# Routed graph layer, then adjacency-biased multi-head attention with layer norms

A Trainium2 kernel in raw Bass, and a series of changes to it. Each change is traced through the code, then its result is given.

The kernel handles 16 batches of 512 rows in two layers: a graph layer whose weights a router picks, then attention over 16 heads with a residual and layer norms. The attention loop runs 16 steps a batch; a step takes one tile of 128 rows and four heads. The tensor queue issues score products ahead into `s_bank`, transposes `prob` into `t_bank`, multiplies `probT` by `v`, and fits twelve dense products per live slot into one of two `dense_bank` buffers. The vector queue adds the adjacency bias and takes row maxima, the scalar queue runs the exponentials and copies transposed blocks to `probT`, and the remaining queues handle loads, packing, softmax weights and stores. Only counted semaphores order the queues against each other, so each wait encodes how many earlier increments must have happened.

## The inputs

The reference program's inputs, by name, type and shape:

~~~text
x: float32 [16, 512, 512]
adj: float32 [16, 512, 512]
L0_gnn_router_w: float32 [512, 4]
L0_gnn_router_b: float32 [4]
L0_gnn_expert_w: float32 [4, 512, 512]
L0_gnn_bn_gamma: float32 [4, 512]
L0_gnn_bn_beta: float32 [4, 512]
L1_gnn_Wq: float32 [512, 512]
L1_gnn_Wk: float32 [512, 512]
L1_gnn_Wv: float32 [512, 512]
L1_gnn_Wo: float32 [512, 512]
~~~

## The kernel

This version passes the check below. Parts that the changes do not touch are left out, as marked.

~~~python
from contextlib import ExitStack
import concourse.bass as bass
from concourse import mybir
P = 128
ALU = mybir.AluOpType
ACT = mybir.ActivationFunctionType
AX = mybir.AxisListType
F32 = mybir.dt.float32
F32R = mybir.dt.float32r
U32 = mybir.dt.uint32
B, N, H = 16, 512, 512
NT = N // P
E = 4
HEADS, HD = 16, 32
G = HEADS // NT
J = 4
STEPS = G * NT
EPS = 1e-5
LOWEST = -3.0e38
QSCALE = float(H) ** -0.5 / 2.0
PARTS = ((0, 0), (0, 1), (1, 0))
SLOTS = ([("k", 2, 0)]
         + [("o", 0, -1), ("o", 1, -1), ("o", 2, -1), ("q", 2, 0), ("o", 3, -1), ("k", 3, 0), ("q", 3, 0)]
         + [("v", 0, 1), ("v", 1, 1), ("v", 2, 1), ("k", 0, 1), ("q", 0, 1), ("v", 3, 1), ("k", 1, 1), ("q", 1, 1)])
AHEAD = STEPS // 2
O_STEPS = {s: i for s, (kind, i, _) in enumerate(SLOTS) if kind == "o"}
O_ADDED = {s + 1: i for s, i in O_STEPS.items()}
O_NORMED = {s + 2: i for s, i in O_STEPS.items()}
X_LOADS = {2: 0, 4: 1, 5: 2, 6: 3}
Y_STEPS = {5: 0, 6: 1, 7: 2, 8: 3}
RELU_STEPS = {1: (0,), 2: (1, 2), 3: (3,)}
Y_NORMED = {s + 1: i for s, i in Y_STEPS.items()}
XT_EARLY, XT_MIDDLE = {8: 0, 9: 1}, {9: 2, 10: 3}
OT_STEPS = {0: 3, 6: 0, 8: 1, 12: 2}
ACT_COPIES_3 = (3, 4, 5, 6)
def copies_act(b, s, n=0):
    return (3 * STEPS + len(ACT_COPIES_3)) * b + 3 * s + sum(x < s for x in ACT_COPIES_3) + n
def copies_dve(b, s):
    return (STEPS - len(ACT_COPIES_3)) * b + s - sum(x < s for x in ACT_COPIES_3)
def x1_tile(b, t):
    return (NT * (2 * b - 2) + t) % (NT + 1)
def residual_tile(b, t):
    return (NT * (2 * b + 1) + t) % (NT + 1)
def need(eng, sem, count):
    if not isinstance(count, int) or count > 0:
        eng.wait_ge(sem, count)
def f32(ap):
    return ap.bitcast(F32)
def gnn_program(nc, x, adj, adj_t, router_wt, router_b, expert_w, bn_gamma, bn_beta, WqT, WkT, WvT, WoT, out):
    outT_dram = nc.dram_tensor("outT_spill", [B, H, N], F32).ap()
    x1_dram = nc.dram_tensor("x1_spill", [B, N, H], F32).ap()
    def rows(dram, b):
        return dram[bass.ds(b, 1)].rearrange("o (t p) n -> p (o t) n", p=P)
    def row_tile(dram, b, t):
        return dram[bass.ds(b, 1), t * P:(t + 1) * P, :].rearrange("o p n -> p (o n)")
    with ExitStack() as ctx:
        sems = {}
        def sem(name):
            sems[name] = ctx.enter_context(nc.semaphore(name))
            return sems[name]
        def sb(stack, name, shape, dt=F32):
            return stack.enter_context(nc.sbuf_tensor(name, shape, dt))
        bank = [ctx.enter_context(nc.psum_tensor(f"bank{i}", [P, 512], F32)) for i in range(8)]
# ... lines 64 to 181 left out
        s_ps = sem("s_ps")
        s_max = sem("s_max")
        neg_done = sem("neg_done")
        exp_done = sem("exp_done")
        p_ps = sem("p_ps")
        pT_act = sem("pT_act")
        pT_dve = sem("pT_dve")
# ... lines 189 to 211 left out
        def by_block(ps):
            return ps[:, :].rearrange("p (h n) -> p h n", n=P)
# ... lines 214 to 219 left out
        def wait_apart(eng, sem, count):
            if isinstance(count, int):
                need(eng, sem, count)
            else:
                count = eng.to_reg(count)
                eng.wait_ge(ident_zero, 1)
                eng.wait_ge(sem, count)
        def layer0_over(eng):
            eng.wait_ge(outT_ps, NT * B)
            eng.wait_ge(outT_sb, NT * B)
            eng.wait_ge(outT_kept, B)
            eng.wait_ge(outT_spilled, 16 * B)
        def iterations(body):
            for b in range(B):
                body(b, b % 2, b == 0, b == B - 1)
        def is_live(slot, first, last):
            rel = SLOTS[slot][2]
            return not (rel < 0 and first) and not (rel > 0 and last)
        block = ctx.enter_context(nc.Block())
        @block.sync
        def _(sp):
            def load0(b):
                wait_apart(sp, x_lo, b)
                wait_apart(sp, x_added, 3 * b)
                sp.dma_start(x_raw[:, :, :], rows(x, b)).then_inc(x_in, 16)
                wait_apart(sp, adjT_lo, b)
                sp.dma_start(adj_raw[:, :, :], rows(adj_t, b)).then_inc(adj_in, 16)
            def spill_outT(b):
                wait_apart(sp, outT_sb, NT * b + NT)
                sp.dma_start(rows(outT_dram, b), outT[:, :, :]).then_inc(outT_spilled, 16)
# ... lines 250 to 265 left out
            def load_adj(b, t, reused):
                if reused:
                    wait_apart(sp, s_max, 64 * (b - 1) + J * (12 + t) + J)
                sp.dma_start(adj_sb[:, t, :], row_tile(adj, b, t)).then_inc(adj1_in[t], 16)
            def load_yT(b, par):
                wait_apart(sp, pv_ps, 8 * (b - 1))
                sp.dma_start(v[:, par, :, :], rows(outT_dram, b)).then_inc(yT_in, 16)
            def pack(m, b, g):
                ring = g % 2
                wait_apart(sp, s_ps, 64 * b + 16 * (g - 1))
                dst = kp if m == "k" else qp
                for half, split in ((0, stage_hi[m]), (1, stage_lo[m])):
                    wait_apart(sp, split, NT * b + g + 1)
                    for part in ((half, half + 2) if m == "k" else (2 * half, 2 * half + 1)):
                        sp.dma_start(f32(dst[part * HD:(part + 1) * HD, ring, :, :]).rearrange("p j n -> p (j n)"),
                                     f32(stage[m][half][:, :])).then_inc(packed[m], 16)
            def spill_x1(b):
                wait_apart(sp, x1_done, NT * b + NT)
                for t in range(NT):
                    sp.dma_start(row_tile(x1_dram, b, t), z[:, x1_tile(b, t), :]).then_inc(x1_spilled, 16)
            def load_x1(b, last):
                sp.wait_ge(x1_spilled, 64 * (b + 1 if last else b + 2))
                sp.wait_ge(xT_ps, NT * (b + 1 if last else b + 2))
                for t in range(NT):
                    if t == 0 or last:
                        need(sp, out_stored[NT - 1 if t == 0 else t - 1], 16 * b)
                    sp.dma_start(z[:, residual_tile(b, t), :], row_tile(x1_dram, b, t)).then_inc(x1_back, 16)
            layer0_over(sp)
# ... lines 294 to 298 left out
            for g in range(2):
                pack("k", 0, g)
                pack("q", 0, g)
            def batch(b, par, first, last):
                if not last:
                    load_yT(b + 1, 1 - par)
                for s in range(STEPS):
                    kind, i, rel = SLOTS[s]
                    if kind in "kq" and is_live(s, first, last):
                        pack(kind, b + rel, i)
                    if s == 9 and not last:
# ... lines 310 to 318 left out
        def _(pool):
# ... lines 320 to 337 left out
            def layer_norm_rstd(which, b, t, mv_sem, eps_sem, rstd_sem):
                wait_apart(pool, mv_sem, NT * b + t + 1)
                nc.gpsimd.tensor_scalar(veps[:, which, t % 2, :], mv_ln[:, which, t % 2, 1:2], EPS, None,
                                        ALU.add).then_inc(eps_sem, 1)
                pool.wait_ge(eps_sem, NT * b + t + 1)
                nc.gpsimd.tensor_tensor(rstd[:, which, t % 2, :], veps[:, which, t % 2, :],
                                        minus_half[:, 0:1], ALU.pow).then_inc(rstd_sem, 1)
# ... lines 345 to 362 left out
            def store_out(b, t):
                wait_apart(pool, f_done, NT * b + t + 1)
                pool.dma_start(row_tile(out, b, t), z[:, residual_tile(b, t), :]).then_inc(out_stored[t], 16)
            def load_x(b, t, first):
                if t == 0:
                    pool.wait_ge(x1_spilled, 64 * b)
                    pool.wait_ge(xT_ps, NT * b)
                else:
                    need(pool, out_stored[t - 1], 16 * (b - 1))
                pool.dma_start(z[:, x1_tile(b, t), :], row_tile(x, b, t)).then_inc(x1_x_in[t], 16)
# ... lines 373 to 375 left out
            for t in range(NT):
                layer_norm_rstd(0, 0, t, y_mv, y_eps, y_rstd)
            def batch(b, par, first, last):
                for s in range(STEPS):
                    if s in X_LOADS and not last:
                        load_x(b + 1, X_LOADS[s], first)
                    if s % NT == 3:
                        softmax_weights(b, s // NT)
                    if s in O_ADDED and not first:
                        layer_norm_rstd(1, b - 1, O_ADDED[s], f_mv, f_eps, f_rstd)
                    if s in O_NORMED and not first:
                        store_out(b - 1, O_NORMED[s])
                    if s in Y_STEPS and not last:
                        layer_norm_rstd(0, b + 1, Y_STEPS[s], y_mv, y_eps, y_rstd)
# ... lines 390 to 395 left out
        def _(pe):
# ... lines 397 to 408 left out
            def out_tile(b, i):
                if i == 0:
                    pe.wait_ge(sel_lo, b + 1)
                if i < 2:
                    need(pe, outT_sb, NT * (b - 1) + 3 + i)
                else:
                    pe.wait_ge(outT_sb, NT * b + i - 1)
                ps = out_bank[i % 2]
# ... lines 417 to 423 left out
            def score_product(b):
                pe.wait_ge(scored, E * b + E)
                need(pe, route, 5 * b)
                mm(score_bank[0:1, 0:E], inv_n[:, :], score_part[:, :], start=True, stop=True).then_inc(score_ps, 1)
            pe.wait_ge(consts_made, 5 + E)
            z_tiles(0)
            def batch0(b):
                for i in range(NT):
                    out_tile(b, i)
                z_tiles(b + 1)
# ... lines 434 to 441 left out
            for i in range(NT):
                out_tile(B - 1, i)
            def y_rows(b, t, ps, par):
                pe.wait_ge(yT_relu, NT * b + NT)
                for kt in range(NT):
                    ins = nc.tensor.transpose(ps[:, kt * P:(kt + 1) * P],
                                              v[:, par, kt, t * P:(t + 1) * P], ident[:, :])
                ins.then_inc(y_ps, 1)
            def x1_transpose(b, t, ps):
                pe.wait_ge(x1_done, NT * b + t + 1)
                for ht in range(NT):
                    ins = nc.tensor.transpose(ps[:, ht * P:(ht + 1) * P],
                                              z[:, x1_tile(b, t), ht * P:(ht + 1) * P], ident[:, :])
                ins.then_inc(xT_ps, 1)
            def dense(kind, b, i, tiles, ps):
                if kind == "o" and i == 0:
                    pe.wait_ge(oT_lo, NT * b + tiles[-1] + 1)
                if kind == "v" and tiles[0] == 0:
                    pe.wait_ge(xT_lo, NT * b + i + 1)
                if kind == "k" and i == 0 and tiles[0] == 0:
                    pe.wait_ge(xT_lo, NT * b + NT)
                for t in tiles:
                    for n, (a, c) in enumerate(PARTS):
                        if kind in "kq":
                            w, m = wT[kind][a][:, t, i * P:(i + 1) * P], xT[c][:, t, :]
                        elif kind == "v":
                            w, m = xT[a][:, t, i * P:(i + 1) * P], wT["v"][c][:, t, :]
                        else:
                            w, m = oT[a][:, t, i * P:(i + 1) * P], wT["o"][c][:, t, :]
                        ins = mm(ps[:, :], w, m, start=(t == 0 and n == 0), stop=(t == NT - 1 and n == 2))
                if tiles[-1] == NT - 1:
                    ins.then_inc(dense_ps[kind], 1)
            def dense_product(kind, b, i, n, ps):
                t, (a, c) = n // 3, PARTS[n % 3]
                if kind == "o" and i == 0 and n % 3 == 0:
                    pe.wait_ge(oT_lo, NT * b + t + 1)
                if kind == "v" and n == 0:
                    pe.wait_ge(xT_lo, NT * b + i + 1)
                if kind == "k" and i == 0 and n == 0:
                    pe.wait_ge(xT_lo, NT * b + NT)
                if kind in "kq":
                    w, m = wT[kind][a][:, t, i * P:(i + 1) * P], xT[c][:, t, :]
                elif kind == "v":
                    w, m = xT[a][:, t, i * P:(i + 1) * P], wT["v"][c][:, t, :]
                else:
                    w, m = oT[a][:, t, i * P:(i + 1) * P], wT["o"][c][:, t, :]
                ins = mm(ps[:, :], w, m, start=(n == 0), stop=(n == 3 * NT - 1))
                if n == 3 * NT - 1:
                    ins.then_inc(dense_ps[kind], 1)
            def scores(b, s, heads):
                g, t = s // NT, s % NT
                if t == 0 and heads[0] == 0:
                    for m in "kq":
                        pe.wait_ge(packed[m], 64 * (NT * b + g + 1))
                for j in heads:
                    if j == 3:
                        pe.wait_ge(s_max, 64 * b + J * s + 1)
                    else:
                        need(pe, s_max, 64 * b + (J * s if j == 0 else J * (s - 1) + j + 1))
                    mm(s_bank[j][:, :], qp[:, g % 2, j, t * P:(t + 1) * P], kp[:, g % 2, j, :],
                       start=True, stop=True).then_inc(s_ps, 1)
            def weigh_v(b, s, par):
                g, t = s // NT, s % NT
                if s == 1:
                    pe.wait_ge(v_done, NT * b + NT)
                if t == 1:
                    need(pe, o_norm, G * b + g)
                pe.wait_ge(pT_act, copies_act(b, s + 1))
                pe.wait_ge(pT_dve, copies_dve(b, s + 1))
                for mt in range(NT):
                    for j in range(J):
                        c = (g * J + j) * HD
                        ins = mm(pv_bank[j * HD:(j + 1) * HD, (t - 1) * P:(t + 1) * P], v[:, par, mt, c:c + HD],
                                 probT[:, j, mt, :], start=(mt == 0), stop=(mt == NT - 1), skip_group_check=True)
                ins.then_inc(pv_ps, 1)
            def spread_recip(b, g):
                pe.wait_ge(wide_done, G * b + g + 1)
                for t in range(NT):
                    ins = nc.tensor.transpose(t_bank[0][:, t * P:(t + 1) * P],
                                              recip_wide[:, J * t:J * t + J, :].rearrange("p a d -> p (a d)"),
                                              ident[:, :])
                ins.then_inc(r_ps, 1)
            def prob_block(b, s, j, mt):
                if mt == 0:
                    pe.wait_ge(exp_done, 64 * b + J * s + j + 1)
                ins = nc.tensor.transpose(t_bank[j % 2][:, mt * P:(mt + 1) * P],
                                          prob[:, s % 2, j, mt * P:(mt + 1) * P], ident[:, :])
                if mt == NT - 1:
                    ins.then_inc(p_ps, 1)
            def t_bank_freed(n, b, s):
                if n == 0 or (s - 1) % STEPS in ACT_COPIES_3:
                    need(pe, pT_act, copies_act(b, s))
                else:
                    need(pe, pT_dve, copies_dve(b, s))
            pe.wait_ge(w_lo, 4)
# ... lines 537 to 540 left out
            for t in range(2):
                x1_transpose(0, t, first_xT_bank[t])
            for s in range(AHEAD, STEPS):
                kind, i, _ = SLOTS[s]
                if s in (AHEAD + 1, AHEAD + 2):
                    x1_transpose(0, s - AHEAD + 1, first_xT_bank[s - AHEAD + 1])
                if s == AHEAD:
                    pe.wait_ge(y_sum, 1)
                elif s == AHEAD + 1:
                    pe.wait_ge(xT_lo, 1)
                else:
                    pe.wait_ge(freed[SLOTS[s - 2][0]], SLOTS[s - 2][1] + 1)
                dense(kind, 0, i, range(NT), dense_bank[s % 2])
            scores(0, 0, (0, 1, 2))
            scores(0, 0, (3,))
            scores(0, 1, (0, 1, 2))
            def batch(b, par, first, last):
                reader = [(freed[SLOTS[s][0]], NT * b + SLOTS[s][1] + 1) for s in (STEPS - 2, STEPS - 1)]
                for s in range(STEPS):
                    kind, i, rel = SLOTS[s]
                    there = is_live(s, first, last)
                    other = (s + 1) % 2
                    group_end = s % NT == 0 and not (first and s == 0)
                    late = s in XT_EARLY and not last
                    def next_score(j, ahead):
                        if s + ahead < STEPS:
                            scores(b, s + ahead, (j,))
                        elif not last:
                            scores(b + 1, s + ahead - STEPS, (j,))
                    def project(first_product, count):
                        if there:
                            if first_product == 0:
                                pe.wait_ge(*reader[s % 2])
                            for n in range(first_product, first_product + count):
                                dense_product(kind, b + rel, i, n, dense_bank[s % 2])
                    def transpose_and_project(j, first_product):
                        for mt in range(NT):
                            prob_block(b, s, j, mt)
                            project(first_product + mt, 1)
                    def transpose_alone(j):
                        for mt in range(NT):
                            prob_block(b, s, j, mt)
                    if late:
                        pe.wait_ge(*reader[s % 2])
                        x1_transpose(b + 1, XT_EARLY[s], dense_bank[s % 2])
                        reader[s % 2] = (xT_lo, NT * (b + 1) + XT_EARLY[s] + 1)
                    even = s % 2 == 0
                    t_bank_freed(0, b, s)
                    if group_end:
                        spread_recip(b if s else b - 1, s // NT - 1 if s else G - 1)
                    if even and not late:
                        project(0, 4)
                    if last and s == STEPS - 1:
                        dense("o", b, 1, range(NT - 1), last_o_bank[1])
                    if even or late:
                        next_score(3, 1)
                    if s > 0 and even:
                        weigh_v(b, s - 1, par)
                    elif s == 0 and not first:
                        weigh_v(b - 1, STEPS - 1, 1 - par)
                    if group_end:
                        pe.wait_ge(r_sb, G * b + s // NT)
                    if late:
                        transpose_alone(0)
                    elif even:
                        transpose_and_project(0, 4)
                    else:
                        transpose_and_project(0, 0)
                        next_score(3, 1)
                    t_bank_freed(1, b, s)
                    if late:
                        transpose_alone(1)
                    elif even:
                        transpose_and_project(1, 8)
                    else:
                        transpose_and_project(1, 4)
                    if s in Y_STEPS and not last:
                        pe.wait_ge(*reader[other])
                        y_rows(b + 1, Y_STEPS[s], dense_bank[other], 1 - par)
                        reader[other] = (y_sum, NT * (b + 1) + Y_STEPS[s] + 1)
                    if s in XT_MIDDLE and not last:
                        pe.wait_ge(*reader[other])
                        x1_transpose(b + 1, XT_MIDDLE[s], dense_bank[other])
                        reader[other] = (xT_lo, NT * (b + 1) + XT_MIDDLE[s] + 1)
                    if last and s == STEPS - 2:
                        for n in range(2):
                            pe.wait_ge(*reader[n])
                        dense("o", b, 0, range(NT - 1), last_o_bank[0])
                    if last and s == STEPS - 1:
                        pe.wait_ge(s_max, 64 * B)
                        dense("o", b, 2, range(NT - 1), last_o_bank[2])
                    pe.wait_ge(pT_act, copies_act(b, s, 1))
                    if late:
                        transpose_and_project(2, 0)
                        project(4, 8)
                    elif even:
                        transpose_alone(2)
                    else:
                        transpose_and_project(2, 8)
                    pe.wait_ge(pT_act, copies_act(b, s, 2))
                    for mt in range(NT):
                        prob_block(b, s, 3, mt)
                        if mt < J - 1:
                            next_score(mt, 2)
                    if there:
                        reader[s % 2] = (freed[kind], NT * (b + rel) + i + 1)
            iterations(batch)
            pe.wait_ge(pT_act, copies_act(B, 0))
            spread_recip(B - 1, G - 1)
            weigh_v(B - 1, STEPS - 1, 1)
            dense("o", B - 1, 3, range(NT - 1), last_o_bank[3])
            for i in range(NT):
                dense("o", B - 1, i, (NT - 1,), last_o_bank[i])
        @block.scalar
        def _(act):
            def copy(dst, src, scale=1.0):
                return nc.scalar.activation(dst, src, ACT.Copy, scale=scale)
            def split_x(b):
                act.wait_ge(x_in, 16 * b + 16)
                need(act, z_ps, NT * b)
                copy(x_part[0][:, :, :], x_raw[:, :, :]).then_inc(x_hi, 1)
            def adjT_high(b):
                act.wait_ge(adj_in, 16 * b + 16)
                need(act, z_ps, NT * b)
                copy(adjT[0][:, :, :], adj_raw[:, :, :]).then_inc(adjT_hi, 1)
            def pick_expert(b):
                wait_apart(act, route, 5 * b + 4)
                no = act.value_load(index8[0:1, 0:1], min_val=0, max_val=E - 1)
                need(act, outT_ps, NT * b)
                copy(w_sel[0][:, :, :],
                     expert[:, bass.ds(no, 1), :, :].rearrange("p o t n -> p (o t) n")).then_inc(sel_hi, 1)
            def z_high(b, t):
                act.wait_ge(z_ps, NT * b + t + 1)
                need(act, outT_ps, NT * b)
                copy(zT[0][:, t, :], z_bank[t][:, :]).then_inc(z_hi, 1)
            def z_and_expert(b):
                z_high(b, 0)
                pick_expert(b)
                for t in range(1, NT):
                    z_high(b, t)
            def copy_outT(b, tiles=range(NT)):
                for t in tiles:
                    act.wait_ge(outT_ps, NT * b + t + 1)
                    if t == 0:
                        need(act, outT_spilled, 16 * b)
                        need(act, outT_st, NT * b)
                    copy(outT[:, t, :], out_bank[t % 2][:, :]).then_inc(outT_sb, 1)
            def weight_high(i):
                act.wait_ge(raw_in, 16 * i + 16)
                m = "kqvo"[i]
                copy(wT[m][0][:, :, :], w_raw[:, :, :], QSCALE if m == "q" else 1.0).then_inc(w_hi, 1)
            split_x(0)
            adjT_high(0)
# ... lines 694 to 699 left out
            def batch0(b):
                split_x(b + 1)
                adjT_high(b + 1)
                copy_outT(b)
                z_and_expert(b + 1)
# ... lines 705 to 711 left out
            layer0_over(act)
            def relu_yT(b, t, par):
                if t == 0:
                    act.wait_ge(yT_in, 16 * b + 16)
                nc.scalar.activation(v[:, par, t, :], v[:, par, t, :], ACT.Relu,
                                     bias=bn_bias[:, bass.ds(b, 1), t:t + 1].rearrange("p o c -> p (o c)"),
                                     scale=bn_scale[:, bass.ds(b, 1), t:t + 1].rearrange("p o c -> p (o c)")).then_inc(yT_relu, 1)
            def xT_high(b, t, ps):
                act.wait_ge(xT_ps, NT * b + t + 1)
                need(act, dense_ps["q"], NT * b)
                copy(xT[0][:, :, t * P:(t + 1) * P], by_block(ps)).then_inc(xT_hi, 1)
            def dense_out(s, b, par):
                kind, i, _ = SLOTS[s]
                ps = dense_bank[s % 2]
                act.wait_ge(dense_ps[kind], NT * b + i + 1)
                if kind == "v":
                    if i == 0:
                        act.wait_ge(y_ps, NT * b + NT)
                    copy(v[:, par, i, :], ps[:, :]).then_inc(v_done, 1)
                else:
                    need(act, packed[kind], 64 * (NT * b + i))
                    copy(stage[kind][0][:, :], ps[:, :]).then_inc(stage_hi[kind], 1)
            def exp(b, s, j):
                g, t = s // NT, s % NT
                if j == 0:
                    act.wait_ge(neg_done, 16 * b + s + 1)
                    if t == 0:
                        need(act, wide_done, G * b + g - 1)
                nc.scalar.activation(prob[:, s % 2, j, :], prob[:, s % 2, j, :], ACT.Exp, scale=2.0,
                                     bias=neg_max[:, s % 2, j:j + 1],
                                     accum_out=row_sum[:, g % 2, J * t + j:J * t + j + 1]).then_inc(exp_done, 1)
            def copy_probT(b, s, j):
                act.wait_ge(p_ps, 64 * b + J * s + j + 1)
                copy(probT[:, j, :, s % 2 * P:(s % 2 + 1) * P], by_block(t_bank[j % 2])).then_inc(pT_act, 1)
            def copy_recip(b, g):
                act.wait_ge(r_ps, G * b + g + 1)
                need(act, oT_lo, G * b + g)
                copy(recip[:, :], t_bank[0][:, :]).then_inc(r_sb, 1)
            def oT_high(b, g):
                act.wait_ge(o_norm, G * b + g + 1)
                if g == 0:
                    need(act, dense_ps["o"], NT * b)
                copy(oT[0][:, g, :], recip[:, :]).then_inc(oT_hi, 1)
# ... lines 755 to 757 left out
            for t in range(NT):
                xT_high(0, t, first_xT_bank[t])
            for s in range(AHEAD, STEPS):
                dense_out(s, 0, 0)
            for j in range(J):
                exp(0, 0, j)
            def batch(b, par, first, last):
                for s in range(STEPS):
                    nb, ns = (b, s + 1) if s + 1 < STEPS else (b + 1, 0)
                    ahead = not (last and ns == 0)
                    group_end = s % NT == 0 and not (first and s == 0)
                    gb, gg = (b, s // NT - 1) if s > 0 else (b - 1, G - 1)
                    if group_end:
                        copy_recip(gb, gg)
                    if s in XT_EARLY and not last:
                        xT_high(b + 1, XT_EARLY[s], xT_bank[XT_EARLY[s]])
                    copy_probT(b, s, 0)
                    copy_probT(b, s, 1)
                    if s in OT_STEPS and not (first and s == 0):
                        oT_high(b if s else b - 1, OT_STEPS[s])
                    if s in XT_MIDDLE and not last:
                        xT_high(b + 1, XT_MIDDLE[s], xT_bank[XT_MIDDLE[s]])
# ... lines 780 to 785 left out
                    kind, i, rel = SLOTS[s]
                    if kind != "o" and is_live(s, first, last):
                        dense_out(s, b + rel, 1 - par)
                    if ahead:
                        exp(nb, ns, 2)
                        exp(nb, ns, 3)
                    if s in RELU_STEPS and not last:
                        for t in RELU_STEPS[s]:
                            relu_yT(b + 1, t, 1 - par)
            iterations(batch)
            copy_recip(B - 1, G - 1)
            oT_high(B - 1, G - 1)
        @block.vector
        def _(dve):
            tt = nc.vector.tensor_tensor
            def low(dst, ps, hi):
                return tt(dst, ps, f32(hi), ALU.subtract)
            def sum_x(b):
                dve.wait_ge(x_in, 16 * b + 16)
                tt(x_sum[:, :], x_raw[:, 0, :], x_raw[:, 1, :], ALU.add).then_inc(x_added, 1)
                for t in (2, 3):
                    dve.wait_ge(x_added, 3 * b + t - 1)
                    tt(x_sum[:, :], x_sum[:, :], x_raw[:, t, :], ALU.add).then_inc(x_added, 1)
            def adjT_low(b):
                need(dve, z_ps, NT * b)
                dve.wait_ge(adjT_hi, b + 1)
                tt(adjT[1][:, :, :], adj_raw[:, :, :], f32(adjT[0][:, :, :]), ALU.subtract).then_inc(adjT_lo, 1)
            def x_low(b):
                need(dve, z_ps, NT * b)
                dve.wait_ge(x_hi, b + 1)
                tt(x_part[1][:, :, :], x_raw[:, :, :], f32(x_part[0][:, :, :]), ALU.subtract).then_inc(x_lo, 1)
            def score(b):
                need(dve, score_ps, b)
                need(dve, route, 5 * b)
                wait_apart(dve, x_added, 3 * b + 3)
                for e in range(E):
                    wait_apart(dve, scored, E * b + e - 1)
                    nc.vector.tensor_tensor_reduce(product_bank[e % 2][:, :], x_sum[:, :], rw[:, e, :], 1.0, 0.0, ALU.mult, ALU.add,
                                                   score_part[:, e:e + 1]).then_inc(scored, 1)
# ... lines 825 to 839 left out
            def sel_low(b):
                wait_apart(dve, route, 5 * b + 4)
                no = dve.value_load(index8[0:1, 0:1], min_val=0, max_val=E - 1)
                dve.wait_ge(sel_hi, b + 1)
                tt(w_sel[1][:, :, :], expert[:, bass.ds(no, 1), :, :].rearrange("p o t n -> p (o t) n"),
                   f32(w_sel[0][:, :, :]), ALU.subtract).then_inc(sel_lo, 1)
            def z_low(b, tiles=range(NT)):
                need(dve, outT_ps, NT * b)
                for t in tiles:
                    dve.wait_ge(z_hi, NT * b + t + 1)
                    low(zT[1][:, t, :], z_bank[t][:, :], zT[0][:, t, :]).then_inc(z_lo, 1)
            def out_stats(b, t):
                dve.wait_ge(outT_sb, NT * b + t + 1)
                nc.vector.bn_stats(st_bn[:, t, :], outT[:, t, :]).then_inc(outT_st, 1)
                wait_apart(dve, outT_st, NT * b + t + 1)
                if t == 0:
                    wait_apart(dve, outT_kept, b)
                nc.vector.bn_aggr(mv_now[:, t, :], st_bn[:, t, :]).then_inc(outT_mv, 1)
            def keep_stats(b):
                dve.wait_ge(outT_mv, NT * b + NT)
                nc.vector.tensor_copy(mv[:, bass.ds(b, 1), :].rearrange("p o c -> p (o c)"),
                                      mv_now[:, :, :].rearrange("p t c -> p (t c)")).then_inc(outT_kept, 1)
# ... lines 862 to 888 left out
            def weight_low(i):
                m = "kqvo"[i]
                dve.wait_ge(w_hi, i + 1)
                if m == "q":
                    ins = nc.vector.scalar_tensor_tensor(out=wT[m][1][:, :, :], in0=w_raw[:, :, :], scalar=QSCALE,
                                                         in1=f32(wT[m][0][:, :, :]), op0=ALU.mult, op1=ALU.subtract)
                else:
                    ins = tt(wT[m][1][:, :, :], w_raw[:, :, :], f32(wT[m][0][:, :, :]), ALU.subtract)
                ins.then_inc(w_lo, 1)
# ... lines 898 to 904 left out
            def link(ins):
                chain[0] += 1
                ins.then_inc(bn_chain, 1)
                dve.wait_ge(bn_chain, chain[0])
# ... lines 909 to 946 left out
            dve.wait_ge(bn_chain, chain[0])
            nc.vector.memset(veps[:, :, :, :], 1.0).then_inc(bn_ready, 1)
            layer0_over(dve)
            def norm_stats(which, b, t, sum_sem, st_sem, mv_sem, rstd_sem):
                dve.wait_ge(sum_sem, NT * b + t + 1)
                tile = (residual_tile if which else x1_tile)(b, t)
                nc.vector.bn_stats(st_ln[:, which, t % 2, :], z[:, tile, :]).then_inc(st_sem, 1)
                wait_apart(dve, st_sem, NT * b + t + 1)
                nc.vector.bn_aggr(mv_ln[:, which, t % 2, :], st_ln[:, which, t % 2, :]).then_inc(mv_sem, 1)
            def normalise(which, b, t, rstd_sem, done_sem):
                dve.wait_ge(rstd_sem, NT * b + t + 1)
                tile = (residual_tile if which else x1_tile)(b, t)
                nc.vector.tensor_scalar(z[:, tile, :], z[:, tile, :], mv_ln[:, which, t % 2, 0:1],
                                        rstd[:, which, t % 2, 0:1], ALU.subtract, ALU.mult).then_inc(done_sem, 1)
            def add_y(b, t, ps):
                dve.wait_ge(x1_x_in[t], 16 * b + 16)
                dve.wait_ge(y_ps, NT * b + t + 1)
                tile = x1_tile(b, t)
                tt(z[:, tile, :], ps[:, :], z[:, tile, :], ALU.add).then_inc(y_sum, 1)
            def x1_stats(b, t):
                norm_stats(0, b, t, y_sum, y_st, y_mv, y_rstd)
            def x1_norm(b, t):
                normalise(0, b, t, y_rstd, x1_done)
            def xT_low(b, t, ps):
                dve.wait_ge(xT_hi, NT * b + t + 1)
                low(xT[1][:, :, t * P:(t + 1) * P], by_block(ps),
                    xT[0][:, :, t * P:(t + 1) * P]).then_inc(xT_lo, 1)
            def stage_low(s, b):
                kind, i, _ = SLOTS[s]
                dve.wait_ge(stage_hi[kind], NT * b + i + 1)
                low(stage[kind][1][:, :], dense_bank[s % 2][:, :], stage[kind][0][:, :]).then_inc(stage_lo[kind], 1)
            def bias_and_max(b, s, heads):
                g, t = s // NT, s % NT
                if heads[0] == 0:
                    dve.wait_ge(adj1_in[t], 16 * b + 16)
                    if t == 0:
                        need(dve, live_chain, 3 * (G * b + g - 1))
                for j in heads:
                    need(dve, p_ps, 64 * b + J * (s - 2) + j + 1)
                    wait_apart(dve, s_ps, 64 * b + J * s + j + 1)
                    nc.vector.tensor_tensor_reduce(prob[:, s % 2, j, :], s_bank[j][:, :], adj_sb[:, t, :], 1.0, LOWEST,
                                                   ALU.add, ALU.max,
                                                   row_max[:, g % 2, J * t + j:J * t + j + 1]).then_inc(s_max, 1)
            def negate_max(b, s):
                g, t = s // NT, s % NT
                dve.wait_ge(s_max, 64 * b + J * s + J)
                need(dve, exp_done, 64 * b + J * (s - 1))
                nc.vector.tensor_scalar(neg_max[:, s % 2, :], row_max[:, g % 2, J * t:J * t + J], -2.0, None,
                                        ALU.mult).then_inc(neg_done, 1)
            def copy_probT(b, s, j):
                dve.wait_ge(p_ps, 64 * b + J * s + j + 1)
                nc.vector.tensor_copy(probT[:, j, :, s % 2 * P:(s % 2 + 1) * P],
                                      by_block(t_bank[j % 2])).then_inc(pT_dve, 1)
            def inverse_sum(b, g):
                dve.wait_ge(exp_done, 64 * b + 16 * g + 16)
                need(dve, wide_done, G * b + g)
                nc.vector.reciprocal(inv_sum[:, :], row_sum[:, g % 2, :]).then_inc(inv_half, 1)
                dve.wait_ge(live_chain, 3 * (G * b + g) + 3)
                dve.wait_ge(inv_half, G * b + g + 1)
                nc.vector.tensor_tensor(zeros_inv[:, :], live[:, :], inv_sum[:, :], ALU.mult).then_inc(inv_done, 1)
            def weigh(b, g):
                dve.wait_ge(r_sb, G * b + g + 1)
                dve.wait_ge(pv_ps, 8 * b + 2 * g + 2)
                tt(recip[:, :], pv_bank[:, :], recip[:, :], ALU.mult).then_inc(o_norm, 1)
            def oT_low(b, g):
                dve.wait_ge(oT_hi, G * b + g + 1)
                low(oT[1][:, g, :], recip[:, :], oT[0][:, g, :]).then_inc(oT_lo, 1)
            def add_residual(b, t, ps):
                dve.wait_ge(x1_back, 64 * b + 64)
                dve.wait_ge(dense_ps["o"], NT * b + t + 1)
                tile = residual_tile(b, t)
                tt(z[:, tile, :], ps[:, :], z[:, tile, :], ALU.add).then_inc(f_sum, 1)
            def out_stats1(b, t):
                norm_stats(1, b, t, f_sum, f_st, f_mv, f_rstd)
            def out_norm(b, t):
                normalise(1, b, t, f_rstd, f_done)
# ... lines 1023 to 1030 left out
            for t in (NT - 2, NT - 1):
                xT_low(0, t, first_xT_bank[t])
            for s in range(AHEAD, STEPS):
                if SLOTS[s][0] != "v":
                    stage_low(s, 0)
            bias_and_max(0, 0, (0, 1, 2))
            bias_and_max(0, 0, (3,))
            negate_max(0, 0)
            def batch(b, par, first, last):
                for s in range(STEPS):
                    nb, ns = (b, s + 1) if s + 1 < STEPS else (b + 1, 0)
                    ahead = not (last and ns == 0)
                    group_end = s % NT == 0 and not (first and s == 0)
                    gb, gg = (b, s // NT - 1) if s > 0 else (b - 1, G - 1)
                    if ahead:
                        bias_and_max(nb, ns, (0,))
                    if s > 0 and s - 1 not in ACT_COPIES_3:
                        copy_probT(b, s - 1, 3)
                    elif s == 0 and not first:
                        copy_probT(b - 1, STEPS - 1, 3)
                    if ahead:
                        bias_and_max(nb, ns, (1, 2))
                    if s > 0:
                        (kind, i, rel), there = SLOTS[s - 1], is_live(s - 1, first, last)
                    else:
                        (kind, i, _), rel, there = SLOTS[STEPS - 1], 0, not first
                    if kind in "kq" and there:
                        stage_low((s - 1) % STEPS, b + rel)
                    if ahead:
                        bias_and_max(nb, ns, (3,))
# ... lines 1061 to 1063 left out
                    if kind == "o" and there:
                        add_residual(b - 1, i, dense_bank[(s - 1) % 2])
                        out_stats1(b - 1, i)
                    if s in O_NORMED and not first:
                        out_norm(b - 1, O_NORMED[s])
                    if s in Y_NORMED and not last:
# ... lines 1070 to 1072 left out
                    if s > 1 and s - 1 in OT_STEPS:
                        oT_low(b, OT_STEPS[s - 1])
                    if group_end:
                        weigh(gb, gg)
                    if s == 0 and not first:
                        oT_low(b - 1, OT_STEPS[s])
                    if s in Y_STEPS and not last:
# ... lines 1080 to 1083 left out
            iterations(batch)
            copy_probT(B - 1, STEPS - 1, 3)
            weigh(B - 1, G - 1)
            oT_low(B - 1, G - 1)
# ... lines 1088 to 1093 left out
BN_VAR = 16
BN_BANK = 2
_INS = ["x", "adj", "L0_gnn_router_w", "L0_gnn_router_b", "L0_gnn_expert_w", "L0_gnn_bn_gamma", "L0_gnn_bn_beta",
        "L1_gnn_Wq", "L1_gnn_Wk", "L1_gnn_Wv", "L1_gnn_Wo"]
_LAID = _INS[:2] + ["adj_t"] + _INS[2:]
def kernel(**inputs):
# ... lines 1100 to 1112 left out
    for name in _LAID:
        a = _np.ascontiguousarray(given[name])
        arrays[f"in_{name}_dram"] = a
        args.append(nc.dram_tensor(f"in_{name}_dram", a.shape, _mybir.dt.from_np(a.dtype), kind="ExternalInput").ap())
    args.append(nc.dram_tensor("out_0_dram", (B, N, H), _mybir.dt.from_np(_np.dtype("float32")),
# ... lines 1118 to 1122 left out
~~~

## The check

Each version is built for the chip and then run in the instruction-level simulator with its race detector on. The run must end, and the outputs must be finite and agree with the reference within bounds. A version can fail by a data race (a PSUM bank conflict among them), a semaphore race, a deadlock, NaN or inf, wrong values, a read of memory that it has not written, or a refusal by the build. The simulator fills memory that was never written with NaN and refuses most reads of bytes that still belong to an earlier tile.

## Change 1, to the kernel above

~~~diff
--- before.py
+++ after.py
@@ -610,7 +610,7 @@
                     t_bank_freed(1, b, s)
                     if late:
                         transpose_alone(1)
-                    elif even:
+                    elif group_end:
                         transpose_and_project(1, 8)
                     else:
                         transpose_and_project(1, 4)
~~~

The change makes `group_end` instead of `even` decide whether the step's head 1 transposes are interleaved with dense products from 8 or from 4. Two things are to be checked: whether every live slot still issues `dense_product` numbers 0 to 11 exactly once into its `dense_bank`, and whether `dense_ps[kind]` receives every increment that `dense_out` waits for.

A live slot needs products 0 to 11, and only number 11 reaches `ins.then_inc(dense_ps[kind], 1)` in `dense_product`. At step 0 of batch 0 `even` is true, but `not (first and s == 0)` makes `group_end` false. `project(0, 4)` issues 0 to 3 and `transpose_and_project(0, 4)` issues 4 to 7. Head 1 now takes `transpose_and_project(1, 4)`, so 4 to 7 are added again, and head 2 takes `transpose_alone(2)`. Products 8 to 11 are never issued.

The prologue's slots 11 and 14 leave `dense_ps["k"]` at 2, while `dense_out` for slot `("k", 2, 0)` waits for 3. Slot 6 loses its increment the same way, so the next one belongs to step 11.

The tensor queue stops in step 1. Before head 2 it waits for `copies_act(0, 1, 1)`, which is 4, and `pT_act` has step 0's three copies. The fourth is `copy_probT(0, 1, 0)`, queued behind the stuck `dense_out`. Each queue waits for the other. The doubled sum in `dense_bank[0]` is a second fault, but `dense_out` stops before reading it.

Verdict: it deadlocks.

Result: the version deadlocked.

~~~text
DeadlockException: Deadlock detected!
simulate(): machine quiescent with 9 timeline(s) still parked — deadlock:
  Core 0: ACT waits for PE, PE waits for ACT.
  The program has branches, so an instruction said to be still to come may never run.
  Core 0: ACT is stuck at I-18836 (EventSemaphore, just before kernel.py:657): dense_ps_k (Sem158) is 2 and must be >= 3. PE I-3904 (Matmult, kernel.py:488) would add 1, but comes 469 instructions after I-3326, where PE is stuck; 29 more instructions would add to it.
  Core 0: PE is stuck at I-3326 (EventSemaphore, just before kernel.py:527): pT_act (Sem174) is 3 and must be >= 4. ACT I-18841 (Activation, kernel.py:657) would add 1, but comes 4 instructions after I-18836, where ACT is stuck; 828 more instructions would add to it.
[cut]
~~~

## Change 2, to the kernel above

~~~diff
--- before.py
+++ after.py
@@ -493,11 +493,11 @@
                 if t == 0 and heads[0] == 0:
                     for m in "kq":
                         pe.wait_ge(packed[m], 64 * (NT * b + g + 1))
+                if heads[0] == 0:
+                    need(pe, s_max, 64 * b + J * s)
+                else:
+                    pe.wait_ge(s_max, 64 * b + J * s + 1)
                 for j in heads:
-                    if j == 3:
-                        pe.wait_ge(s_max, 64 * b + J * s + 1)
-                    else:
-                        need(pe, s_max, 64 * b + (J * s if j == 0 else J * (s - 1) + j + 1))
                     mm(s_bank[j][:, :], qp[:, g % 2, j, t * P:(t + 1) * P], kp[:, g % 2, j, :],
                        start=True, stop=True).then_inc(s_ps, 1)
             def weigh_v(b, s, par):
~~~

The change replaces the per-head `s_max` waits in `scores` with one wait per call, its count chosen by whether the call starts at head 0. Two things are to be checked: whether each `s_bank[j]` has been read by `bias_and_max` before `scores` overwrites it, and whether the `s_max` count awaited for heads 1 and 2 is reachable without tensor-queue work placed after that wait.

`bias_and_max` reads `s_bank[j]` and adds one to `s_max` per head, in the order 0 to 3, on a queue that the Trainium skill's PSUM page calls strict FIFO. Head j of step s - 1 has been read at count `64 * b + J * (s - 1) + j + 1`, never above 64b + 4s. A call starting at head 0 waits for 64b + 4s, which covers all of `scores(0, 1, (0, 1, 2))`; any other call waits for one more. Each bank is read before it is overwritten, and heads 0 and 3 called alone keep their counts.

At step 0 of batch 0, `next_score(1, 2)` waits for 9, given by `bias_and_max(0, 2, (0,))`. That needs `s_ps` 9, completed by `next_score(0, 2)` just before, and `p_ps` 1, from head 0's transposes.

In the vector queue it stands ahead of `copy_probT(b, s - 1, 3)`, which needs the transposes behind the wait. One step earlier, `bias_and_max(nb, ns, (3,))` needs `next_score(3, 1)`, `weigh` needs the step's `weigh_v`, and `stage_low` and `add_residual` serve the previous slot. All of these precede the wait.

Verdict: it passes the check.

Result: the version passed the check.

## Change 3, to the kernel above

~~~diff
--- before.py
+++ after.py
@@ -584,33 +584,32 @@
                         pe.wait_ge(*reader[s % 2])
                         x1_transpose(b + 1, XT_EARLY[s], dense_bank[s % 2])
                         reader[s % 2] = (xT_lo, NT * (b + 1) + XT_EARLY[s] + 1)
-                    even = s % 2 == 0
                     t_bank_freed(0, b, s)
                     if group_end:
                         spread_recip(b if s else b - 1, s // NT - 1 if s else G - 1)
-                    if even and not late:
-                        project(0, 4)
+                        if not late:
+                            project(0, 4)
                     if last and s == STEPS - 1:
                         dense("o", b, 1, range(NT - 1), last_o_bank[1])
-                    if even or late:
+                    if group_end or late:
                         next_score(3, 1)
-                    if s > 0 and even:
-                        weigh_v(b, s - 1, par)
-                    elif s == 0 and not first:
-                        weigh_v(b - 1, STEPS - 1, 1 - par)
                     if group_end:
                         pe.wait_ge(r_sb, G * b + s // NT)
                     if late:
                         transpose_alone(0)
-                    elif even:
+                    elif group_end:
                         transpose_and_project(0, 4)
                     else:
                         transpose_and_project(0, 0)
                         next_score(3, 1)
+                    if s > 0 and s % 2 == 0:
+                        weigh_v(b, s - 1, par)
+                    elif s == 0 and not first:
+                        weigh_v(b - 1, STEPS - 1, 1 - par)
                     t_bank_freed(1, b, s)
                     if late:
                         transpose_alone(1)
-                    elif even:
+                    elif group_end:
                         transpose_and_project(1, 8)
                     else:
                         transpose_and_project(1, 4)
@@ -633,7 +632,7 @@
                     if late:
                         transpose_and_project(2, 0)
                         project(4, 8)
-                    elif even:
+                    elif group_end:
                         transpose_alone(2)
                     else:
                         transpose_and_project(2, 8)
~~~

The change lets `group_end` instead of `even` select the order of dense products and transposes, and moves `weigh_v` after the head 0 transposes. Two things are to be checked: whether every live slot still issues products 0 to 11 once and in order, and whether `weigh_v` has finished reading both halves of `probT` before the scalar queue's `copy_probT` for head 0 writes one.

Three orders of products remain. A `group_end` step that is not `late` issues 0 to 3 by `project(0, 4)`, 4 to 7 with head 0 and 8 to 11 with head 1. A `late` step issues 0 to 3 with head 2 and 4 to 11 by `project(4, 8)`. Every other step issues 0 to 3, 4 to 7 and 8 to 11 with heads 0, 1 and 2. Each live slot therefore gets products 0 to 11 once, in order.

At step 2 of batch 0, `prob_block(0, 2, 0, 3)` raises `p_ps` to 9, and `weigh_v(0, 1, 0)` is issued behind it. Its operand `probT[:, j, mt, :]` spans 256 columns, both halves. The scalar queue's `copy_probT(0, 2, 0)` waits for `p_ps` 9 and writes columns 0 to 127 of head 0.

The Trainium skill's TensorE page states that matmuls complete in program order. Count 9 therefore covers what was issued up to that transpose, and none of the 16 products of `weigh_v` after it. The copy can replace head 0's step 0 probabilities while the four of those products with `j` 0 read them, which is a data race on `probT`.

Verdict: it fails with a data race.

Result: the version failed with a data race.

~~~text
RaceCondition: Single-core race (core 0)
WRITE(probT) without proper synchronization with prior op READ(probT) which is PE instruction #1747, but this WRITE is only synchronized with PE instructions through #1745.
Prior Instruction I-3354 :  PE Matmult wait:S[pT_dve]>=2 out=[dt.float32@bank6_set:[[512, 32], [1, 256]]] in=[dt.float32@probT_set:[[4096, 128], [1, 256]], dt.float32@v_set:[[4096, 128], [1, 32]]] start_tensor_calc=True stop_tensor_calc=False tile_size=(128, 32) tile_position=(0, 0) 
Current Instruction I-18854 : ACT Activation wait:S[p_ps]>=9 out=[dt.float32@probT_set:[[4096, 128], [256, 4], [1, 128]]] in=[dt.float32@bank4_set:[[512, 128], [1, 512]], 0, 1, 0] func=ActivationFunctionType.Copy  update:S[pT_act]++1
~~~
